# A change to a kernel

A Trainium2 kernel in raw Bass. Each change is traced through the code before it is run; then its result is given, and at the end why.

## The inputs

From the reference program:

~~~python
kernel_name = 'mk_dlrm_tower_d1_rec_r8_f53d0b'
~~~

The reference program's inputs, by name, type and shape:

~~~text
dense_ctx: float32 [2048, 16]
ids: int32 [2048, 40]
tbl_0: float32 [12500, 32]
tbl_1: float32 [1000, 32]
tbl_2: float32 [12500, 32]
tbl_3: float32 [12500, 32]
tbl_4: float32 [1250, 32]
tbl_5: float32 [1250, 32]
tbl_6: float32 [12500, 32]
tbl_7: float32 [1250, 32]
tbl_8: float32 [12500, 32]
tbl_9: float32 [1000, 32]
tbl_10: float32 [12500, 32]
tbl_11: float32 [125000, 32]
tbl_12: float32 [125000, 32]
tbl_13: float32 [125000, 32]
tbl_14: float32 [1000, 32]
tbl_15: float32 [1250, 32]
tbl_16: float32 [1250, 32]
tbl_17: float32 [1250, 32]
tbl_18: float32 [1250, 32]
tbl_19: float32 [1000, 32]
tbl_20: float32 [125000, 32]
tbl_21: float32 [125000, 32]
tbl_22: float32 [12500, 32]
tbl_23: float32 [125000, 32]
tbl_24: float32 [1000, 32]
tbl_25: float32 [12500, 32]
tbl_26: float32 [1000, 32]
tbl_27: float32 [1250, 32]
tbl_28: float32 [12500, 32]
tbl_29: float32 [1000, 32]
tbl_30: float32 [12500, 32]
tbl_31: float32 [1000, 32]
tbl_32: float32 [1000, 32]
tbl_33: float32 [12500, 32]
tbl_34: float32 [12500, 32]
tbl_35: float32 [1000, 32]
tbl_36: float32 [1250, 32]
tbl_37: float32 [12500, 32]
tbl_38: float32 [1250, 32]
tbl_39: float32 [1000, 32]
W_top1: float32 [796, 512]
b_top1: float32 [512]
W_top2: float32 [512, 256]
b_top2: float32 [256]
W_top3: float32 [256, 1]
L0_rec_W: float32 [780, 32, 32]
~~~

## The kernel

This version passes the check below.

~~~python
import numpy as np
import concourse.bass as bass
from concourse import mybir
from contextlib import ExitStack
FP32 = mybir.dt.float32
FP32R = mybir.dt.float32r
INT32 = mybir.dt.int32
ALU = mybir.AluOpType
ACT = mybir.ActivationFunctionType
P = 128
BATCH, FIELDS, DIM = 2048, 40, 32
DENSE, HID1, HID2 = 16, 512, 256
PAIRS = FIELDS * (FIELDS - 1) // 2
HALVES = 2
TB = HALVES * P
TILES = BATCH // TB
PER = P // DIM
STAGES = FIELDS // PER
LEFTS = FIELDS - 1
GROUPS = [(c, m) for c in range(STAGES) for m in range(c + 1)]
NG = len(GROUPS)
GROUPS_BEFORE = [c * (c + 1) // 2 for c in range(STAGES + 1)]
Z_SLOTS = P // (PER * PER)
Z_BLOCKS = -(-NG // Z_SLOTS)
SCRATCH = 4096
PROD_SLOTS = 3
TURNS = 3
def lefts(c, m):
    return [i for i in range(PER * m, PER * m + PER) if i < PER * c + PER - 1]
def first_stage(i):
    return (i + 1) // PER
def chunk_at(i, c):
    return sum(STAGES - first_stage(x) for x in range(i)) + c - first_stage(i)
CHUNKS = chunk_at(LEFTS - 1, STAGES - 1) + 1
def pair(i, j):
    return i * FIELDS - i * (i + 1) // 2 + j - i - 1
def new_lefts(c):
    return [i for i in range(PER * c - 1, PER * c + PER - 1) if i >= 0]
PE_BATCHES = 4
BATCH_ORDER = [0, 4, 5, 1, 6, 2, 7, 3, 8, 9]
def pieces(c):
    width = STAGES - c
    parts = -(-width // PER)
    cuts = [width * x // parts for x in range(parts + 1)]
    return [(i, a, b - a) for i in new_lefts(c) for a, b in zip(cuts, cuts[1:])]
PIECES = [(c, *piece) for c in range(PE_BATCHES) for piece in pieces(c)]
PIECES_TO = [sum(x[0] <= c for x in PIECES) for c in range(PE_BATCHES)]
def jobs_of(first, last):
    jobs = {k: [] for k in range(NG)}
    if first:
        for p, (c, *_) in enumerate(PIECES[PIECES_TO[0]:], PIECES_TO[0]):
            at = (p - PIECES_TO[c - 1]) * c // len(pieces(c))
            jobs[GROUPS_BEFORE[c - 1] + at].append(("piece", p, 0))
    for c in range(1, STAGES if last else STAGES + 1):
        for x in range(TURNS):
            m = min(c - 1, x + 1) if c < STAGES else STAGES - 1 - TURNS + x
            jobs[GROUPS_BEFORE[c - 1] + m].append(("turn", c, x))
    for t in range(Z_BLOCKS - 1):
        for m in range(HID1 // P):
            jobs[Z_SLOTS * (t + 1) + 3 + m].append(("hid1", t, m))
    if not first:
        for m in range(HID1 // P):
            jobs[2 + m].append(("hid1", Z_BLOCKS - 1, m))
        for k, job in ((14, ("hid2", 0, 0)), (15, ("hid2", 0, 1)), (19, ("hid2", 1, 0)),
                       (20, ("hid2", 1, 1)), (25, ("out", 0, 0))):
            jobs[k].append(job)
    return jobs
JOBS = {(first, last): jobs_of(first, last) for first, last in ((True, False), (False, False), (False, True))}
TAIL = HID2 // P + 1
def z_rows():
    rows = np.full((P, Z_BLOCKS), PAIRS + DENSE, np.int32)
    for k, (c, m) in enumerate(GROUPS):
        for i in lefts(c, m):
            for s in range(PER):
                if PER * c + s > i:
                    rows[P // PER * (i % PER) + PER * (k % Z_SLOTS) + s, k // Z_SLOTS] = pair(i, PER * c + s)
    for d in range(DENSE):
        rows[P // PER * (d // PER) + PER * (Z_SLOTS - 1) + d % PER, Z_BLOCKS - 1] = PAIRS + d
    return rows
def constants():
    ones = np.zeros((P, Z_SLOTS, P // PER), np.float32)
    for p in range(P):
        for r in range(Z_SLOTS):
            ones[p, r, PER * r + p // DIM] = 1.0
    copy2 = np.zeros((PER, DIM, PER + 2, DIM), np.float32)
    for e in range(DIM):
        copy2[:, e, 2:4, e] = 1.0
    return {"ident": np.eye(P, dtype=np.float32), "ones": ones, "z_rows": z_rows(),
            "copy2": copy2.reshape(P, (PER + 2) * DIM)}
def dlrm_tower_kernel(nc, ids, tables, dense, w_pairs, w_top1, b_top1, w_top2, b_top2, w_top3,
                      ident_in, ones_in, z_rows_in, copy2_in, out):
    ids_v = ids.rearrange("(t h p) f -> p t h f", p=P, h=HALVES)
    dense_v = dense.rearrange("(t h p) (a d) -> t h p a d", p=P, h=HALVES, a=PER)
    out_v = out.rearrange("(t b) o -> t o b", b=TB)
    w2_v = w_top2.rearrange("(t p) n -> p t n", p=P)
    w_v = w_pairs.rearrange("k e f -> e k f")
    ctx = ExitStack()
    with ctx:
        def sb(name, shape, dt=FP32):
            return ctx.enter_context(nc.sbuf_tensor(name, shape, dt))
        def pb(name, shape):
            return ctx.enter_context(nc.psum_tensor(name, shape, FP32))
        def sem(name):
            return ctx.enter_context(nc.semaphore(name))
        w_split = sb("w_split", [P, CHUNKS, P], FP32R)
        w1 = sb("w1", [P, Z_BLOCKS, HID1])
        w3 = sb("w3", [P, HID2 // P])
        b1 = sb("b1", [P, HID1 // P])
        b2 = sb("b2", [P, HID2 // P])
        ident = sb("ident_sb", [P, P])
        ones = sb("ones_sb", [P, Z_SLOTS, P // PER])
        rows_sb = sb("rows_sb", [P, Z_BLOCKS], INT32)
        ids_all = sb("ids_all", [P, TILES, HALVES, FIELDS], INT32)
        wide = (STAGES * P, (STAGES - PE_BATCHES) * P, (STAGES - PE_BATCHES - 1) * P)
        with nc.sbuf_tensor("w_raw0", [P, wide[0]], FP32) as raw0:
            pass
        w_lo0 = sb("w_lo0", [P, wide[0]], FP32R)
        w_raw = [raw0] + [sb(f"w_raw{x}", [P, wide[x]]) for x in (1, 2)]
        with nc.sbuf_tensor("w_hi0", [P, wide[0]], FP32R) as hi0:
            pass
        h2_y = sb("h2_y", [P, wide[0]])
        w_hi = [hi0] + [sb(f"w_hi{x}", [P, wide[x]], FP32R) for x in (1, 2)]
        copy2 = sb("copy2_sb", [P, (PER + 2) * DIM], FP32R)
        ids_now = sb("ids_now", [P, HALVES, FIELDS], INT32)
        rows = sb("rows", [P, STAGES, HALVES, PER * DIM])
        hilo = sb("hilo", [P, 2, HALVES * PER, 2, 2, DIM], FP32R)
        stack = sb("stack", [P, LEFTS, TB], FP32R)
        right = sb("right", [P, 2, TB])
        prod = sb("prod", [P, PROD_SLOTS, PER, TB])
        dense_pad = sb("dense_pad", [P, HALVES, PER, P // PER])
        z = sb("z", [P, 2, TB])
        h1 = w_raw[0][:, 0:HID1 // P * TB].rearrange("p (m b) -> p m b", b=TB)
        h2 = h2_y[:, 0:HID2 // P * TB].rearrange("p (m b) -> p m b", b=TB)
        y = h2_y[0:1, HID2 // P * TB:HID2 // P * TB + TB]
        w2 = [w_raw[1 + x][:, 0:2 * HID2].rearrange("p (t n) -> p t n", n=HID2) for x in range(2)]
        copy2_raw = prod[:, 0, 0, 0:(PER + 2) * DIM]
        t_ps = [pb(f"t_ps{s}", [P, PER, TB]) for s in range(2)]
        z_ps = pb("z_ps", [P, 2, TB])
        h1_ps = pb("h1_ps", [P, HID1 // P, TB])
        piece_ps = [h1_ps[:, 2 * x:2 * x + 2, :].rearrange("p m b -> p (m b)") for x in range(2)]
        aux_ps = pb("aux_ps", [P, 2, TB])
        ids_loaded = sem("ids_loaded")
        consts_loaded = sem("consts_loaded")
        mlp_loaded = sem("mlp_loaded")
        rows_loaded = sem("rows_loaded")
        w1_zeroed = sem("w1_zeroed")
        w1_loaded = sem("w1_loaded")
        raw_zeroed = sem("raw_zeroed")
        dense_zeroed = sem("dense_zeroed")
        dense_loaded = sem("dense_loaded")
        copy2_loaded = sem("copy2_loaded")
        copy2_ready = sem("copy2_ready")
        raw_loaded = [sem(f"raw_loaded{x}") for x in range(3)]
        lo_placed = [None] + [sem(f"lo_placed{x}") for x in (1, 2)]
        hi_placed = [None] + [sem(f"hi_placed{x}") for x in (1, 2)]
        piece_filled = sem("piece_filled")
        piece_taken = sem("piece_taken")
        w_hi_made = sem("w_hi_made")
        w_lo_made = sem("w_lo_made")
        ids_copied = sem("ids_copied")
        stages_begun = sem("stages_begun")
        gathered = [sem(f"gathered{c}") for c in range(STAGES)]
        hi_ready = sem("hi_ready")
        hilo_ready = sem("hilo_ready")
        turned = sem("turned")
        turn_taken = sem("turn_taken")
        t_ready = sem("t_ready")
        prod_ready = sem("prod_ready")
        prod_used = sem("prod_used")
        z_whole = sem("z_whole")
        z_taken = sem("z_taken")
        z_used = sem("z_used")
        h1_taken = sem("h1_taken")
        tail_filled = sem("tail_filled")
        tail_taken = sem("tail_taken")
        y_free = sem("y_free")
        y_stored = sem("y_stored")
        block = ctx.enter_context(nc.Block())
        CONSTS, MLP_LOADS = 2, 5
        STAGE_INC = 16 * PER * HALVES
        STAGE_TURNS = STAGES * TURNS
        def slot(c):
            return 0 if c < PE_BATCHES else 1 + (c - PE_BATCHES) % 2
        def before(c):
            return [x for x in range(c) if slot(x) == slot(c)]
        def batch(c):
            for i in new_lefts(c):
                q = i + 1 - PER * c
                yield i, q, slice(q * DIM, (q + 1) * DIM)
        def raw_loads(c):
            return sum(16 * len(new_lefts(x)) for x in before(c) + [c])
        def placed(c):
            return 2 * raw_loads(c)
        def made(c):
            return BATCH_ORDER.index(c) + 1
        @block.sync
        def _(sp):
            sp.dma_start(ids_all[:, :, :, :], ids_v).then_inc(ids_loaded, 16)
            def load_batch(c):
                for i, q, at in batch(c):
                    sp.dma_start(
                        w_raw[slot(c)][at, q * DIM:(STAGES - c) * P].rearrange("e (k f) -> e k f", f=DIM),
                        w_v[:, pair(i, i + 1):pair(i, i + 1) + FIELDS - 1 - i, :],
                    ).then_inc(raw_loaded[slot(c)], 16)
            def place_batch(c):
                sp.wait_ge(w_lo_made, made(c))
                for part, of, to in ((1, w_raw[slot(c)][:, :], lo_placed),
                                     (0, w_hi[slot(c)][:, :].bitcast(FP32), hi_placed)):
                    for i, _, at in batch(c):
                        for q in (2 * part, 2 * part + 1):
                            sp.dma_start(w_split[q * DIM:(q + 1) * DIM, chunk_at(i, c):
                                                 chunk_at(i, STAGES - 1) + 1, :].bitcast(FP32),
                                         of[at, 0:(STAGES - c) * P].rearrange("p (c x) -> p c x", x=P),
                                         ).then_inc(to[slot(c)], 16)
            def load_dense(n):
                for h in range(HALVES):
                    sp.dma_start(dense_pad[:, h, :, P // PER - PER:P // PER],
                                 dense_v[n, h]).then_inc(dense_loaded, 16)
            sp.wait_ge(raw_zeroed, 1)
            load_batch(0)
            load_batch(PE_BATCHES)
            load_batch(PE_BATCHES + 1)
            sp.wait_ge(dense_zeroed, 1)
            load_dense(0)
            for c in range(PE_BATCHES, STAGES):
                place_batch(c)
                if c - PE_BATCHES + 1 < PE_BATCHES:
                    sp.wait_ge(raw_zeroed, 2 + c - PE_BATCHES)
                    load_batch(c - PE_BATCHES + 1)
                if c + 2 < STAGES:
                    sp.wait_ge(lo_placed[slot(c)], placed(c))
                    load_batch(c + 2)
            for x, c in enumerate((STAGES - 2, STAGES - 1)):
                sp.wait_ge(lo_placed[slot(c)], placed(c))
                sp.dma_start(w2[slot(c) - 1], w2_v[:, 2 * (slot(c) - 1):2 * slot(c), :]).then_inc(mlp_loaded, 16)
            with sp.Fori(1, TILES) as n:
                sp.wait_ge(z_whole, n)
                load_dense(n)
                sp.wait_ge(tail_taken, n * TAIL)
                sp.dma_start(out_v[n - 1], y).then_inc(y_stored, 16)
                sp.wait_ge(y_stored, n * 16)
                sp.sem_inc(y_free, 1)
            sp.wait_ge(tail_taken, TILES * TAIL)
            sp.dma_start(out_v[TILES - 1], y).then_inc(y_stored, 16)
            sp.wait_ge(y_stored, 16 * TILES)
        @block.gpsimd
        def _(pool):
            pool.wait_ge(ids_loaded, 16)
            def copy_ids(n, half):
                fields = slice(half * FIELDS // 2, (half + 1) * FIELDS // 2)
                nc.gpsimd.tensor_copy(ids_now[:, :, fields], ids_all[:, n, :, fields]).then_inc(ids_copied, 1)
                pool.wait_ge(ids_copied, n * 2 + half + 1)
            def tile(n, first):
                for c in range(STAGES):
                    if c in (0, 2):
                        half = c // 2
                        if not first:
                            for x in range(half * STAGES // 2, (half + 1) * STAGES // 2):
                                pool.wait_ge(gathered[x], n * STAGE_INC)
                        copy_ids(n, half)
                    if not first:
                        pool.wait_ge(turned, n * STAGE_TURNS + TURNS * (c + 1) - STAGE_TURNS)
                    pool.sem_inc(stages_begun, 1)
                    for f in range(PER):
                        for h in range(HALVES):
                            field = PER * c + f
                            nc.gpsimd.indirect_dma_start(
                                rows[:, c, h, f * DIM:(f + 1) * DIM], None, tables[field],
                                bass.IndirectOffsetOnAxis(ap=ids_now[:, h, field:field + 1], axis=0),
                            ).then_inc(gathered[c], 16)
                    if first and c == 2:
                        pool.wait_ge(rows_loaded, 16)
                        pool.wait_ge(w1_zeroed, 1)
                        for t in range(Z_BLOCKS):
                            nc.gpsimd.indirect_dma_start(
                                w1[:, t, :], None, w_top1,
                                bass.IndirectOffsetOnAxis(ap=rows_sb[:, t:t + 1], axis=0),
                                bounds_check=PAIRS + DENSE - 1, oob_is_err=False,
                            ).then_inc(w1_loaded, 16)
            tile(0, True)
            with pool.Fori(1, TILES) as n:
                tile(n, False)
        @block.scalar
        def _(act):
            act.dma_start(ident[:, :], ident_in).then_inc(consts_loaded, 16)
            act.dma_start(ones[:, :, :], ones_in).then_inc(consts_loaded, 16)
            act.dma_start(copy2_raw, copy2_in).then_inc(copy2_loaded, 16)
            act.dma_start(rows_sb[:, :], z_rows_in).then_inc(rows_loaded, 16)
            def load_mlp():
                with nc.allow_non_contiguous_dma(reason="a few columns of 128 values"):
                    act.dma_start(w3[:, :], w_top3.rearrange("(t p) o -> p (t o)", p=P)).then_inc(mlp_loaded, 16)
                    act.dma_start(b1[:, :], b_top1.rearrange("(t p) -> p t", p=P)).then_inc(mlp_loaded, 16)
                    act.dma_start(b2[:, :], b_top2.rearrange("(t p) -> p t", p=P)).then_inc(mlp_loaded, 16)
            def weights_hi(c):
                act.wait_ge(raw_loaded[slot(c)], raw_loads(c))
                if slot(c) and before(c):
                    act.wait_ge(hi_placed[slot(c)], placed(before(c)[-1]))
                cols = slice(0, (STAGES - c) * P)
                nc.scalar.activation(w_hi[slot(c)][:, cols], w_raw[slot(c)][:, cols],
                                     ACT.Copy).then_inc(w_hi_made, 1)
            def take_piece(p):
                c, i, first, chunks = PIECES[p]
                at = chunk_at(i, c) + first
                act.wait_ge(piece_filled, p + 1)
                nc.scalar.activation(w_split[:, at:at + chunks, :].rearrange("p c x -> p (c x)"),
                                     piece_ps[p % 2][:, 0:chunks * P], ACT.Copy).then_inc(piece_taken, 1)
            def rows_hi(n, c, fresh):
                act.wait_ge(gathered[c % STAGES], n * STAGE_INC + STAGE_INC * (1 + c // STAGES))
                if not fresh:
                    act.wait_ge(turned, n * STAGE_TURNS + TURNS * (c - 1))
                src = rows[:, c % STAGES].rearrange("p h (f e) -> p (h f) e", e=DIM)
                nc.scalar.activation(hilo[:, c % 2, :, :, 0, :],
                                     src.unsqueeze(2).to_broadcast([P, HALVES * PER, 2, DIM]),
                                     ACT.Copy).then_inc(hi_ready, 1)
            def take_turn(n, c, x, fresh):
                act.wait_ge(turned, n * STAGE_TURNS + TURNS * c + x + 1)
                if x < TURNS - 1:
                    i = PER * (c % STAGES) + 2 * x
                    wide = min(2, LEFTS - i)
                    nc.scalar.activation(stack[:, i:i + wide, :], aux_ps[:, 0:wide, :],
                                         ACT.Copy).then_inc(turn_taken, 1)
                else:
                    if not fresh:
                        act.wait_ge(prod_ready, n * NG + (GROUPS_BEFORE[c - 1] if c else
                                                          GROUPS_BEFORE[STAGES - 1] - NG))
                    nc.scalar.activation(right[:, c % 2, :], aux_ps[:, 0, :],
                                         ACT.Copy).then_inc(turn_taken, 1)
            def take_z(n, first, t):
                if t < Z_BLOCKS - 1:
                    act.wait_ge(prod_used, n * NG + Z_SLOTS * (t + 1))
                else:
                    act.wait_ge(z_whole, n + 1)
                if t >= 2:
                    act.wait_ge(z_used, n * Z_BLOCKS + t - 1)
                elif not first:
                    act.wait_ge(z_used, n * Z_BLOCKS)
                nc.scalar.activation(z[:, t % 2, :], z_ps[:, 0, :], ACT.Copy).then_inc(z_taken, 1)
            def take_h1(n):
                act.wait_ge(z_used, n * Z_BLOCKS)
                for m in range(HID1 // P):
                    last = nc.scalar.activation(h1[:, m, :], h1_ps[:, m, :], ACT.Relu, bias=b1[:, m:m + 1])
                last.then_inc(h1_taken, 1)
            def take_tail(n, kind, m):
                act.wait_ge(tail_filled, n * TAIL + (m + 1 if kind == "hid2" else TAIL) - TAIL)
                if kind == "hid2":
                    nc.scalar.activation(h2[:, m, :], aux_ps[:, 0, :], ACT.Relu,
                                         bias=b2[:, m:m + 1]).then_inc(tail_taken, 1)
                else:
                    act.wait_ge(y_free, n)
                    nc.scalar.activation(y, aux_ps[0:1, 0, :], ACT.Copy).then_inc(tail_taken, 1)
            def tile(n, first, last):
                if not first:
                    take_z(n - 1, False, Z_BLOCKS - 1)
                for k, (c, m) in enumerate(GROUPS):
                    if first and m == 0 and c + 1 < PE_BATCHES:
                        weights_hi(c + 1)
                    if m == 0 and not (last and c == STAGES - 1):
                        rows_hi(n, c + 1, fresh=first and c == 0)
                    for kind, x, y_ in JOBS[first, last][k]:
                        if kind == "piece":
                            take_piece(x)
                        elif kind == "turn":
                            take_turn(n, x, y_, fresh=first and x == 1)
                        elif kind == "hid1" and x == Z_BLOCKS - 1 and y_ == HID1 // P - 1:
                            take_h1(n)
                        elif kind == "out" or (kind == "hid2" and y_ == 1):
                            take_tail(n, kind, x)
                    if k > 0 and k % Z_SLOTS == 0:
                        take_z(n, first, k // Z_SLOTS - 1)
                    if first and m == 0 and PE_BATCHES + 2 + c < STAGES:
                        weights_hi(PE_BATCHES + 2 + c)
            act.wait_ge(copy2_loaded, 16)
            nc.scalar.activation(copy2[:, :], copy2_raw, ACT.Copy).then_inc(copy2_ready, 1)
            weights_hi(0)
            weights_hi(PE_BATCHES)
            for p in range(PIECES_TO[0]):
                take_piece(p)
            weights_hi(PE_BATCHES + 1)
            rows_hi(0, 0, fresh=True)
            load_mlp()
            for x in range(TURNS):
                take_turn(0, 0, x, fresh=True)
            tile(0, True, False)
            act.wait_ge(mlp_loaded, 16 * MLP_LOADS)
            with act.Fori(1, TILES - 1) as n:
                tile(n, False, False)
            tile(TILES - 1, False, True)
            take_z(TILES - 1, False, Z_BLOCKS - 1)
            take_h1(TILES)
            for kind, m in [("hid2", m) for m in range(HID2 // P)] + [("out", 0)]:
                take_tail(TILES, kind, m)
        @block.vector
        def _(dve):
            nc.vector.memset(w_raw[0][0:DIM, P:STAGES * P], 0.0)
            for x in range(3):
                last = nc.vector.memset(w_raw[x][:, 0:P], 0.0)
            last.then_inc(raw_zeroed, 1)
            nc.vector.memset(dense_pad[:, :, :, :], 0.0).then_inc(dense_zeroed, 1)
            dve.sem_inc(y_free, 1)
            def zero_again(c):
                dve.wait_ge(piece_filled, PIECES_TO[c - 1])
                nc.vector.memset(w_raw[0][:, 0:P], 0.0).then_inc(raw_zeroed, 1)
            def weights_lo(c):
                dve.wait_ge(w_hi_made, made(c))
                cols = slice(0, (STAGES - c) * P)
                raw = w_raw[slot(c)][:, cols]
                nc.vector.tensor_tensor(w_lo0[:, cols] if c < PE_BATCHES else raw, raw,
                                        w_hi[slot(c)][:, cols].bitcast(FP32),
                                        ALU.subtract).then_inc(w_lo_made, 1)
            def rows_lo(n, c):
                dve.wait_ge(hi_ready, n * STAGES + c + 1)
                src = rows[:, c % STAGES].rearrange("p h (f e) -> p (h f) e", e=DIM)
                nc.vector.tensor_tensor(hilo[:, c % 2, :, :, 1, :],
                                        src.unsqueeze(2).to_broadcast([P, HALVES * PER, 2, DIM]),
                                        hilo[:, c % 2, :, :, 0, :].bitcast(FP32),
                                        ALU.subtract).then_inc(hilo_ready, 1)
            def tile(n, first, last):
                for k, (c, m) in enumerate(GROUPS):
                    if m == 0:
                        dve.wait_ge(turn_taken, n * STAGE_TURNS + TURNS * (c + 1))
                    g = len(lefts(c, m))
                    dve.wait_ge(t_ready, n * NG + k + 1)
                    if k >= PROD_SLOTS:
                        dve.wait_ge(prod_used, n * NG + k + 1 - PROD_SLOTS)
                    elif k == 0 and not first:
                        dve.wait_ge(prod_used, n * NG)
                    nc.vector.tensor_tensor(
                        prod[:, k % PROD_SLOTS, 0:g, :], t_ps[k % 2][:, 0:g, :],
                        right[:, c % 2, :].unsqueeze(1).to_broadcast([P, g, TB]),
                        ALU.mult).then_inc(prod_ready, 1)
                    if first and m == 0 and c + 1 < PE_BATCHES:
                        weights_lo(c + 1)
                    if m == 0 and not (last and c == STAGES - 1):
                        rows_lo(n, c + 1)
                    if first and m == 0 and PE_BATCHES + 2 + c < STAGES:
                        weights_lo(PE_BATCHES + 2 + c)
                    if first and m == c and c + 2 < PE_BATCHES:
                        zero_again(c + 2)
            weights_lo(0)
            weights_lo(PE_BATCHES)
            weights_lo(PE_BATCHES + 1)
            rows_lo(0, 0)
            zero_again(1)
            nc.vector.memset(w1[:, :, :], 0.0).then_inc(w1_zeroed, 1)
            tile(0, True, False)
            with dve.Fori(1, TILES - 1) as n:
                tile(n, False, False)
            tile(TILES - 1, False, True)
        @block.tensor
        def _(pe):
            def fill_piece(p):
                c, i, first, chunks = PIECES[p]
                q = i + 1 - PER * c
                at, cols = slice(q * DIM, (q + 1) * DIM), slice(first * P, (first + chunks) * P)
                if p == 0 or PIECES[p - 1][0] != c:
                    pe.wait_ge(w_lo_made, made(c))
                if p >= 2:
                    pe.wait_ge(piece_taken, p - 1)
                to = piece_ps[p % 2][:, 0:chunks * P]
                nc.tensor.matmul(to, copy2[at, 2 * DIM:(PER + 2) * DIM], w_hi[0][at, cols],
                                 start=True, stop=False, tile_position=(q * DIM, 0))
                nc.tensor.matmul(to, copy2[at, 0:P], w_lo0[at, cols],
                                 start=False, stop=True, tile_position=(q * DIM, 0),
                                 ).then_inc(piece_filled, 1)
            def transform(n, first, k):
                c, m = GROUPS[k]
                if m == 0:
                    pe.wait_ge(turn_taken, n * STAGE_TURNS + TURNS * c + TURNS - 1)
                    if first:
                        if c < PE_BATCHES:
                            pe.wait_ge(piece_taken, PIECES_TO[c])
                        else:
                            pe.wait_ge(lo_placed[slot(c)], placed(c))
                            pe.wait_ge(hi_placed[slot(c)], placed(c))
                if k >= 2:
                    pe.wait_ge(prod_ready, n * NG + k - 1)
                elif not first:
                    pe.wait_ge(prod_ready, n * NG)
                for i in lefts(c, m):
                    last = nc.tensor.matmul(t_ps[k % 2][:, i % PER, :], w_split[:, chunk_at(i, c), :],
                                            stack[:, i, :], start=True, stop=True)
                last.then_inc(t_ready, 1)
            def sum_products(n, first, k):
                c, m = GROUPS[k]
                t, z_slot = divmod(k, Z_SLOTS)
                pe.wait_ge(prod_ready, n * NG + k + 1)
                if z_slot == 0 and not (first and t == 0):
                    pe.wait_ge(z_taken, n * Z_BLOCKS + t)
                in_block = range(Z_SLOTS * t, min(Z_SLOTS * t + Z_SLOTS, NG))
                for i in lefts(c, m):
                    a = i % PER
                    at = [x for x in in_block if len(lefts(*GROUPS[x])) > a]
                    last = nc.tensor.matmul(
                        z_ps[a * DIM:(a + 1) * DIM, 0, :], ones[:, z_slot, :], prod[:, k % PROD_SLOTS, a, :],
                        start=(k == at[0]), stop=(k == at[-1] and t < Z_BLOCKS - 1),
                        tile_position=(0, a * DIM))
                last.then_inc(prod_used, 1)
            def add_dense(n):
                pe.wait_ge(dense_loaded, n * 16 * HALVES + 16 * HALVES)
                for h in range(HALVES):
                    for a in range(PER):
                        last = nc.tensor.matmul(
                            z_ps[a * DIM:(a + 1) * DIM, 0, h * P:(h + 1) * P],
                            dense_pad[:, h, a, :], ident[:, :], start=False, stop=(h == HALVES - 1),
                            tile_position=(0, a * DIM))
                last.then_inc(z_whole, 1)
            def turn(n, c, x):
                pe.wait_ge(hilo_ready, n * STAGES + c + 1)
                src_c, i = c % STAGES, PER * (c % STAGES) + 2 * x
                if x < TURNS - 1:
                    for d in range(min(2, LEFTS - i)):
                        for h in range(HALVES):
                            src = hilo[:, c % 2, h * PER + 2 * x + d].rearrange("p r q e -> p (r q e)")
                            last = nc.tensor.transpose(aux_ps[:, d, h * P:(h + 1) * P],
                                                       src.bitcast(FP32), ident[:, :])
                else:
                    for h in range(HALVES):
                        last = nc.tensor.transpose(aux_ps[:, 0, h * P:(h + 1) * P],
                                                   rows[:, src_c, h, :], ident[:, :])
                last.then_inc(turned, 1)
            def hid1(t, m):
                return nc.tensor.matmul(h1_ps[:, m, :], w1[:, t, m * P:(m + 1) * P], z[:, t % 2, :],
                                        start=(t == 0 and m % 2 == 0), stop=(t == Z_BLOCKS - 1),
                                        skip_group_check=True)
            def hid2(m, half):
                for t in (2 * half, 2 * half + 1):
                    last = nc.tensor.matmul(aux_ps[:, 0, :], w2[half][:, t % 2, m * P:(m + 1) * P], h1[:, t, :],
                                            start=(t == 0), stop=(t == HID1 // P - 1))
                return last
            def out_row():
                for t in range(HID2 // P):
                    last = nc.tensor.matmul(aux_ps[0:1, 0, :], w3[:, t:t + 1], h2[:, t, :],
                                            start=(t == 0), stop=(t == HID2 // P - 1))
                return last
            def first_layer(n, first, t, m):
                if m == 0:
                    if first and t == 0:
                        pe.wait_ge(w1_loaded, 16 * Z_BLOCKS)
                    pe.wait_ge(z_taken, n * Z_BLOCKS + t + 1)
                    if t == 0 and not first:
                        pe.wait_ge(h1_taken, n)
                last = hid1(t, m)
                if m == HID1 // P - 1:
                    last.then_inc(z_used, 1)
            def tail(n, kind, m, half):
                if kind == "hid2":
                    if m == 0 and half == 0:
                        pe.wait_ge(h1_taken, n)
                    elif half == 0:
                        pe.wait_ge(tail_taken, n * TAIL + m - TAIL)
                    last = hid2(m, half)
                    if half == 1:
                        last.then_inc(tail_filled, 1)
                else:
                    pe.wait_ge(tail_taken, n * TAIL - 1)
                    out_row().then_inc(tail_filled, 1)
            def tile(n, first, last_tile):
                tail_before = False
                taken = 0
                for k, (c, m) in enumerate(GROUPS):
                    transform(n, first, k)
                    if k >= 2:
                        sum_products(n, first, k - 2)
                    elif k == 0 and not first:
                        sum_products(n - 1, False, NG - 1)
                        add_dense(n - 1)
                    for kind, x, y_ in JOBS[first, last_tile][k]:
                        if kind == "piece":
                            fill_piece(x)
                        elif kind == "turn":
                            pe.wait_ge(turn_taken, n * STAGE_TURNS + TURNS * x + y_)
                            if tail_before:
                                pe.wait_ge(tail_taken, n * TAIL + taken - TAIL)
                                tail_before = False
                            turn(n, x, y_)
                        elif kind == "hid1":
                            if x == Z_BLOCKS - 1:
                                pe.wait_ge(z_taken, n * Z_BLOCKS)
                                last = hid1(x, y_)
                                if y_ == HID1 // P - 1:
                                    last.then_inc(z_used, 1)
                            else:
                                first_layer(n, first, x, y_)
                        else:
                            if not tail_before:
                                turns = sum(j[0] == "turn" for kk in range(k + 1)
                                            for j in JOBS[first, last_tile][kk])
                                pe.wait_ge(turn_taken, n * STAGE_TURNS + TURNS + turns)
                            tail(n, kind, x, y_)
                            tail_before = True
                            taken = x + 1 if kind == "hid2" else TAIL
                sum_products(n, first, NG - 2)
            pe.wait_ge(consts_loaded, 16 * CONSTS)
            pe.wait_ge(copy2_ready, 1)
            for p in range(PIECES_TO[0]):
                fill_piece(p)
            for x in range(TURNS):
                if x:
                    pe.wait_ge(turn_taken, x)
                turn(0, 0, x)
            tile(0, True, False)
            pe.wait_ge(mlp_loaded, 16 * MLP_LOADS)
            with pe.Fori(1, TILES - 1) as n:
                tile(n, False, False)
            tile(TILES - 1, False, True)
            sum_products(TILES - 1, False, NG - 1)
            add_dense(TILES - 1)
            pe.wait_ge(z_taken, TILES * Z_BLOCKS)
            for m in range(HID1 // P):
                last = hid1(Z_BLOCKS - 1, m)
            last.then_inc(z_used, 1)
            pe.wait_ge(turn_taken, TILES * STAGE_TURNS)
            for m in range(HID2 // P):
                for half in range(2):
                    tail(TILES, "hid2", m, half)
            tail(TILES, "out", 0, 0)
def kernel(**inputs):
    import concourse.bacc as bacc
    from concourse.bass_utils import run_bass_kernel_spmd
    nc = bacc.Bacc("TRN2", target_bir_lowering=False, num_devices=1, dynamic_dma_scratch_size=SCRATCH)
    names = ["ids"] + [f"tbl_{f}" for f in range(FIELDS)] + [
        "dense_ctx", "L0_rec_W", "W_top1", "b_top1", "W_top2", "b_top2", "W_top3"]
    arrays = {f"in_{name}": np.ascontiguousarray(inputs[name]) for name in names}
    arrays |= {f"const_{name}": a for name, a in constants().items()}
    args = [nc.dram_tensor(name, a.shape, mybir.dt.from_np(a.dtype), kind="ExternalInput").ap()
            for name, a in arrays.items()]
    out = nc.dram_tensor("out", (BATCH, 1), FP32, kind="ExternalOutput").ap()
    dlrm_tower_kernel(nc, args[0], args[1:1 + FIELDS], *args[1 + FIELDS:], out)
    r = run_bass_kernel_spmd(nc, [arrays], core_ids=[0])
    return r.results[0]["out"]
~~~

## The check

Each version is built for the chip and then run in the instruction-level simulator with its race detector on. The run must end, and the outputs must be finite and agree with the reference within bounds. A version can fail by a data race, a semaphore race, a deadlock, NaN or inf, wrong values, a read of memory that it has not written, or a refusal by the build. The simulator fills memory that was never written with NaN and refuses most reads of bytes that still belong to an earlier tile. The race detector takes semaphore waits and drains, with what follows from them, as order. Queue order serves between TensorE's matmuls and transposes, except in the row-tile case below; on another engine it does not order a compute instruction's write after an earlier compute instruction's read, whatever the distance. It also counts as data races, when nothing orders them, two engines on one PSUM bank and 32-partition quadrant, reads included; two matmuls from different row tiles of one tiling mode into one bank and quadrant; and two Pool instructions in which different Q7 cores both read or both write the same 16 partitions, the cores being counted from each operand's start partition. A wait on an engine's compute instruction covers its earlier compute instructions. Most reads of SBUF or PSUM bytes last written under another tensor's name are refused, padding included.

## Change 1, to the kernel above

~~~diff
--- before.py
+++ after.py
@@ -22,7 +22,7 @@
 GROUPS_BEFORE = [c * (c + 1) // 2 for c in range(STAGES + 1)]
 Z_SLOTS = P // (PER * PER)
 Z_BLOCKS = -(-NG // Z_SLOTS)
-SCRATCH = 4096
+SCRATCH = 3072
 PROD_SLOTS = 3
 TURNS = 3
 def lefts(c, m):
@@ -37,7 +37,14 @@
 def new_lefts(c):
     return [i for i in range(PER * c - 1, PER * c + PER - 1) if i >= 0]
 PE_BATCHES = 4
-BATCH_ORDER = [0, 4, 5, 1, 6, 2, 7, 3, 8, 9]
+BATCH_ORDER = [0, 4, 5, 1, 2, 6, 3, 7, 8, 9]
+PARTS_BEFORE = {0: 2, 1: 3}
+PARTS_AFTER = {0: 6, 1: 7, 3: 8, 6: 9}
+PREPARE = {2: (0, (1, 1, 2)), 3: (1, (3, 3, 4)), 4: (4, (6, 7, 8)), 5: (8, (11, 12, 13)),
+           6: (14, (17, 18, 19)), 7: (21, (24, 25, 26)), 8: (28, (32, 33, 34)), 9: (37, (41, 42, 43)),
+           STAGES: (45, (48, 49, 50)), STAGES + 1: (49, (52, 53, 54))}
+AHEAD = 2
+PARTS_AT = {at: c for c, (at, _) in PREPARE.items()}
 def pieces(c):
     width = STAGES - c
     parts = -(-width // PER)
@@ -48,13 +55,14 @@
 def jobs_of(first, last):
     jobs = {k: [] for k in range(NG)}
     if first:
-        for p, (c, *_) in enumerate(PIECES[PIECES_TO[0]:], PIECES_TO[0]):
-            at = (p - PIECES_TO[c - 1]) * c // len(pieces(c))
-            jobs[GROUPS_BEFORE[c - 1] + at].append(("piece", p, 0))
-    for c in range(1, STAGES if last else STAGES + 1):
-        for x in range(TURNS):
-            m = min(c - 1, x + 1) if c < STAGES else STAGES - 1 - TURNS + x
-            jobs[GROUPS_BEFORE[c - 1] + m].append(("turn", c, x))
+        for c, groups in ((2, (0,)), (3, (1, 2))):
+            for p in range(PIECES_TO[c - 1], PIECES_TO[c]):
+                at = groups[(p - PIECES_TO[c - 1]) * len(groups) // len(pieces(c))]
+                jobs[at].append(("piece", p, 0))
+    for c, (_, groups) in PREPARE.items():
+        if c < STAGES or not last:
+            for x, k in enumerate(groups):
+                jobs[k].append(("turn", c, x))
     for t in range(Z_BLOCKS - 1):
         for m in range(HID1 // P):
             jobs[Z_SLOTS * (t + 1) + 3 + m].append(("hid1", t, m))
@@ -107,7 +115,8 @@
         w3 = sb("w3", [P, HID2 // P])
         b1 = sb("b1", [P, HID1 // P])
         b2 = sb("b2", [P, HID2 // P])
-        ident = sb("ident_sb", [P, P])
+        ident_r = sb("ident_r", [P, P], FP32R)
+        ident = ident_r[:, :].bitcast(FP32)
         ones = sb("ones_sb", [P, Z_SLOTS, P // PER])
         rows_sb = sb("rows_sb", [P, Z_BLOCKS], INT32)
         ids_all = sb("ids_all", [P, TILES, HALVES, FIELDS], INT32)
@@ -125,7 +134,7 @@
         rows = sb("rows", [P, STAGES, HALVES, PER * DIM])
         hilo = sb("hilo", [P, 2, HALVES * PER, 2, 2, DIM], FP32R)
         stack = sb("stack", [P, LEFTS, TB], FP32R)
-        right = sb("right", [P, 2, TB])
+        right = sb("right", [P, 3, TB])
         prod = sb("prod", [P, PROD_SLOTS, PER, TB])
         dense_pad = sb("dense_pad", [P, HALVES, PER, P // PER])
         z = sb("z", [P, 2, TB])
@@ -134,6 +143,7 @@
         y = h2_y[0:1, HID2 // P * TB:HID2 // P * TB + TB]
         w2 = [w_raw[1 + x][:, 0:2 * HID2].rearrange("p (t n) -> p t n", n=HID2) for x in range(2)]
         copy2_raw = prod[:, 0, 0, 0:(PER + 2) * DIM]
+        ident_raw = prod[:, 0, 1, 0:P]
         t_ps = [pb(f"t_ps{s}", [P, PER, TB]) for s in range(2)]
         z_ps = pb("z_ps", [P, 2, TB])
         h1_ps = pb("h1_ps", [P, HID1 // P, TB])
@@ -176,9 +186,14 @@
         y_free = sem("y_free")
         y_stored = sem("y_stored")
         block = ctx.enter_context(nc.Block())
-        CONSTS, MLP_LOADS = 2, 5
+        MLP_LOADS = 5
         STAGE_INC = 16 * PER * HALVES
         STAGE_TURNS = STAGES * TURNS
+        def right_slot(c):
+            return 2 if c % STAGES == 1 else c % STAGES % 2
+        def right_before(c):
+            return {1: GROUPS_BEFORE[2] - NG, 0: GROUPS_BEFORE[9] - NG, 3: 0}.get(
+                c % STAGES, GROUPS_BEFORE[c % STAGES - 1]) + c // STAGES * NG
         def slot(c):
             return 0 if c < PE_BATCHES else 1 + (c - PE_BATCHES) % 2
         def before(c):
@@ -193,15 +208,15 @@
             return 2 * raw_loads(c)
         def made(c):
             return BATCH_ORDER.index(c) + 1
+        def load_batch(queue, c):
+            for i, q, at in batch(c):
+                queue.dma_start(
+                    w_raw[slot(c)][at, q * DIM:(STAGES - c) * P].rearrange("e (k f) -> e k f", f=DIM),
+                    w_v[:, pair(i, i + 1):pair(i, i + 1) + FIELDS - 1 - i, :],
+                ).then_inc(raw_loaded[slot(c)], 16)
         @block.sync
         def _(sp):
             sp.dma_start(ids_all[:, :, :, :], ids_v).then_inc(ids_loaded, 16)
-            def load_batch(c):
-                for i, q, at in batch(c):
-                    sp.dma_start(
-                        w_raw[slot(c)][at, q * DIM:(STAGES - c) * P].rearrange("e (k f) -> e k f", f=DIM),
-                        w_v[:, pair(i, i + 1):pair(i, i + 1) + FIELDS - 1 - i, :],
-                    ).then_inc(raw_loaded[slot(c)], 16)
             def place_batch(c):
                 sp.wait_ge(w_lo_made, made(c))
                 for part, of, to in ((1, w_raw[slot(c)][:, :], lo_placed),
@@ -217,19 +232,16 @@
                     sp.dma_start(dense_pad[:, h, :, P // PER - PER:P // PER],
                                  dense_v[n, h]).then_inc(dense_loaded, 16)
             sp.wait_ge(raw_zeroed, 1)
-            load_batch(0)
-            load_batch(PE_BATCHES)
-            load_batch(PE_BATCHES + 1)
+            load_batch(sp, 0)
+            load_batch(sp, PE_BATCHES)
+            load_batch(sp, PE_BATCHES + 1)
             sp.wait_ge(dense_zeroed, 1)
             load_dense(0)
             for c in range(PE_BATCHES, STAGES):
                 place_batch(c)
-                if c - PE_BATCHES + 1 < PE_BATCHES:
-                    sp.wait_ge(raw_zeroed, 2 + c - PE_BATCHES)
-                    load_batch(c - PE_BATCHES + 1)
                 if c + 2 < STAGES:
                     sp.wait_ge(lo_placed[slot(c)], placed(c))
-                    load_batch(c + 2)
+                    load_batch(sp, c + 2)
             for x, c in enumerate((STAGES - 2, STAGES - 1)):
                 sp.wait_ge(lo_placed[slot(c)], placed(c))
                 sp.dma_start(w2[slot(c) - 1], w2_v[:, 2 * (slot(c) - 1):2 * slot(c), :]).then_inc(mlp_loaded, 16)
@@ -282,7 +294,7 @@
                 tile(n, False)
         @block.scalar
         def _(act):
-            act.dma_start(ident[:, :], ident_in).then_inc(consts_loaded, 16)
+            act.dma_start(ident_raw, ident_in).then_inc(copy2_loaded, 16)
             act.dma_start(ones[:, :, :], ones_in).then_inc(consts_loaded, 16)
             act.dma_start(copy2_raw, copy2_in).then_inc(copy2_loaded, 16)
             act.dma_start(rows_sb[:, :], z_rows_in).then_inc(rows_loaded, 16)
@@ -304,6 +316,9 @@
                 act.wait_ge(piece_filled, p + 1)
                 nc.scalar.activation(w_split[:, at:at + chunks, :].rearrange("p c x -> p (c x)"),
                                      piece_ps[p % 2][:, 0:chunks * P], ACT.Copy).then_inc(piece_taken, 1)
+            def load_after_pieces(c):
+                act.wait_ge(raw_zeroed, c + 1)
+                load_batch(act, c)
             def rows_hi(n, c, fresh):
                 act.wait_ge(gathered[c % STAGES], n * STAGE_INC + STAGE_INC * (1 + c // STAGES))
                 if not fresh:
@@ -321,9 +336,8 @@
                                          ACT.Copy).then_inc(turn_taken, 1)
                 else:
                     if not fresh:
-                        act.wait_ge(prod_ready, n * NG + (GROUPS_BEFORE[c - 1] if c else
-                                                          GROUPS_BEFORE[STAGES - 1] - NG))
-                    nc.scalar.activation(right[:, c % 2, :], aux_ps[:, 0, :],
+                        act.wait_ge(prod_ready, n * NG + right_before(c))
+                    nc.scalar.activation(right[:, right_slot(c), :], aux_ps[:, 0, :],
                                          ACT.Copy).then_inc(turn_taken, 1)
             def take_z(n, first, t):
                 if t < Z_BLOCKS - 1:
@@ -352,34 +366,45 @@
                 if not first:
                     take_z(n - 1, False, Z_BLOCKS - 1)
                 for k, (c, m) in enumerate(GROUPS):
-                    if first and m == 0 and c + 1 < PE_BATCHES:
-                        weights_hi(c + 1)
-                    if m == 0 and not (last and c == STAGES - 1):
-                        rows_hi(n, c + 1, fresh=first and c == 0)
+                    if first and k in PARTS_BEFORE:
+                        weights_hi(PARTS_BEFORE[k])
+                    if k in PARTS_AT and not (last and PARTS_AT[k] >= STAGES):
+                        rows_hi(n, PARTS_AT[k], fresh=False)
                     for kind, x, y_ in JOBS[first, last][k]:
                         if kind == "piece":
                             take_piece(x)
+                            if x == PIECES_TO[2] - 1:
+                                load_after_pieces(3)
                         elif kind == "turn":
-                            take_turn(n, x, y_, fresh=first and x == 1)
+                            take_turn(n, x, y_, fresh=first and x == 3)
                         elif kind == "hid1" and x == Z_BLOCKS - 1 and y_ == HID1 // P - 1:
                             take_h1(n)
                         elif kind == "out" or (kind == "hid2" and y_ == 1):
                             take_tail(n, kind, x)
                     if k > 0 and k % Z_SLOTS == 0:
                         take_z(n, first, k // Z_SLOTS - 1)
-                    if first and m == 0 and PE_BATCHES + 2 + c < STAGES:
-                        weights_hi(PE_BATCHES + 2 + c)
-            act.wait_ge(copy2_loaded, 16)
+                    if first and k in PARTS_AFTER:
+                        weights_hi(PARTS_AFTER[k])
+            act.wait_ge(copy2_loaded, 32)
+            nc.scalar.activation(ident_r[:, :], ident_raw, ACT.Copy)
             nc.scalar.activation(copy2[:, :], copy2_raw, ACT.Copy).then_inc(copy2_ready, 1)
             weights_hi(0)
-            weights_hi(PE_BATCHES)
+            weights_hi(4)
             for p in range(PIECES_TO[0]):
                 take_piece(p)
-            weights_hi(PE_BATCHES + 1)
+            load_after_pieces(1)
+            weights_hi(5)
             rows_hi(0, 0, fresh=True)
             load_mlp()
             for x in range(TURNS):
                 take_turn(0, 0, x, fresh=True)
+            weights_hi(1)
+            rows_hi(0, 1, fresh=True)
+            for p in range(PIECES_TO[0], PIECES_TO[1]):
+                take_piece(p)
+            load_after_pieces(2)
+            for x in range(TURNS):
+                take_turn(0, 1, x, fresh=True)
             tile(0, True, False)
             act.wait_ge(mlp_loaded, 16 * MLP_LOADS)
             with act.Fori(1, TILES - 1) as n:
@@ -426,21 +451,24 @@
                         dve.wait_ge(prod_used, n * NG)
                     nc.vector.tensor_tensor(
                         prod[:, k % PROD_SLOTS, 0:g, :], t_ps[k % 2][:, 0:g, :],
-                        right[:, c % 2, :].unsqueeze(1).to_broadcast([P, g, TB]),
+                        right[:, right_slot(c), :].unsqueeze(1).to_broadcast([P, g, TB]),
                         ALU.mult).then_inc(prod_ready, 1)
-                    if first and m == 0 and c + 1 < PE_BATCHES:
-                        weights_lo(c + 1)
-                    if m == 0 and not (last and c == STAGES - 1):
-                        rows_lo(n, c + 1)
-                    if first and m == 0 and PE_BATCHES + 2 + c < STAGES:
-                        weights_lo(PE_BATCHES + 2 + c)
-                    if first and m == c and c + 2 < PE_BATCHES:
-                        zero_again(c + 2)
+                    if first and k in PARTS_BEFORE:
+                        weights_lo(PARTS_BEFORE[k])
+                    if k in PARTS_AT and not (last and PARTS_AT[k] >= STAGES):
+                        rows_lo(n, PARTS_AT[k])
+                    if first and k in PARTS_AFTER:
+                        weights_lo(PARTS_AFTER[k])
+                    if first and k == 0:
+                        zero_again(3)
             weights_lo(0)
-            weights_lo(PE_BATCHES)
-            weights_lo(PE_BATCHES + 1)
+            weights_lo(4)
+            zero_again(1)
+            weights_lo(5)
             rows_lo(0, 0)
-            zero_again(1)
+            weights_lo(1)
+            rows_lo(0, 1)
+            zero_again(2)
             nc.vector.memset(w1[:, :, :], 0.0).then_inc(w1_zeroed, 1)
             tile(0, True, False)
             with dve.Fori(1, TILES - 1) as n:
@@ -501,7 +529,7 @@
                     for a in range(PER):
                         last = nc.tensor.matmul(
                             z_ps[a * DIM:(a + 1) * DIM, 0, h * P:(h + 1) * P],
-                            dense_pad[:, h, a, :], ident[:, :], start=False, stop=(h == HALVES - 1),
+                            dense_pad[:, h, a, :], ident, start=False, stop=(h == HALVES - 1),
                             tile_position=(0, a * DIM))
                 last.then_inc(z_whole, 1)
             def turn(n, c, x):
@@ -511,12 +539,12 @@
                     for d in range(min(2, LEFTS - i)):
                         for h in range(HALVES):
                             src = hilo[:, c % 2, h * PER + 2 * x + d].rearrange("p r q e -> p (r q e)")
-                            last = nc.tensor.transpose(aux_ps[:, d, h * P:(h + 1) * P],
-                                                       src.bitcast(FP32), ident[:, :])
+                            last = nc.tensor.transpose(
+                                aux_ps[:, d, h * P:(h + 1) * P].bitcast(FP32R), src, ident_r[:, :])
                 else:
                     for h in range(HALVES):
                         last = nc.tensor.transpose(aux_ps[:, 0, h * P:(h + 1) * P],
-                                                   rows[:, src_c, h, :], ident[:, :])
+                                                   rows[:, src_c, h, :], ident)
                 last.then_inc(turned, 1)
             def hid1(t, m):
                 return nc.tensor.matmul(h1_ps[:, m, :], w1[:, t, m * P:(m + 1) * P], z[:, t % 2, :],
@@ -585,19 +613,20 @@
                             if not tail_before:
                                 turns = sum(j[0] == "turn" for kk in range(k + 1)
                                             for j in JOBS[first, last_tile][kk])
-                                pe.wait_ge(turn_taken, n * STAGE_TURNS + TURNS + turns)
+                                pe.wait_ge(turn_taken, n * STAGE_TURNS + TURNS * AHEAD + turns)
                             tail(n, kind, x, y_)
                             tail_before = True
                             taken = x + 1 if kind == "hid2" else TAIL
                 sum_products(n, first, NG - 2)
-            pe.wait_ge(consts_loaded, 16 * CONSTS)
+            pe.wait_ge(consts_loaded, 16)
             pe.wait_ge(copy2_ready, 1)
-            for p in range(PIECES_TO[0]):
-                fill_piece(p)
-            for x in range(TURNS):
-                if x:
-                    pe.wait_ge(turn_taken, x)
-                turn(0, 0, x)
+            for c in range(AHEAD):
+                for p in range(PIECES_TO[c - 1] if c else 0, PIECES_TO[c]):
+                    fill_piece(p)
+                for x in range(TURNS):
+                    if c or x:
+                        pe.wait_ge(turn_taken, TURNS * c + x)
+                    turn(0, c, x)
             tile(0, True, False)
             pe.wait_ge(mlp_loaded, 16 * MLP_LOADS)
             with pe.Fori(1, TILES - 1) as n:
~~~

### Trace

1. The diff, in order.
- `SCRATCH` 4096 → 3072: DMA scratch.
- `BATCH_ORDER` becomes `[0, 4, 5, 1, 2, 6, 3, 7, 8, 9]`; new tables `PARTS_BEFORE`, `PARTS_AFTER`, `PREPARE`, `AHEAD`, `PARTS_AT`.
- `jobs_of`: pieces of batch 2 go to group 0, of batch 3 to groups 1 and 2; turns follow `PREPARE`.
- `ident_r` (FP32R) replaces the identity, filled from `ident_raw` in `prod`.
- `right` has three slots, with `right_slot` and `right_before`.
- `load_batch` takes a queue; batches 1 to 3 move from SP to ACT through `load_after_pieces`.
- ACT, DVE and PE prologues and tile loops are reordered; transposes become FP32R; the tail waits use `AHEAD`.

2. Space. `right` grows by 256 × 4 = 1024 bytes per partition, and the scratch falls by 1024. `ident_r` is as large as the old identity. The sum does not grow.

3. Identity. Both `ident_raw` and `copy2_raw` loads increment `copy2_loaded`, and ACT waits for 32, the whole of both, so no partial count can pass. `ident_raw` is `prod[:, 0, 1, 0:128]` and `copy2_raw` is `prod[:, 0, 0, 0:192]`: disjoint. The activation into `ident_r` carries no increment, but the next one does (`copy2_ready`), and a wait on an engine's compute instruction covers its earlier compute instructions. PE waits `copy2_ready` 1 before its first transpose. `consts_loaded` now receives only `ones`: 16, as waited.

4. FP32R transposes: source, identity and output are all 4-byte FP32R, the output through a bitcast of `aux_ps`. The Trainium skill's PSUM page says a transpose writes its input dtype uncast, so the matched dtype is consistent. Nothing printed makes the build refuse it.

5. Does a `right` slot get overwritten early? Stages 0,2,4,6,8 use slot 0, stage 1 uses slot 2, and 3,5,7,9 use slot 1. Stage 2 waits `GROUPS_BEFORE[1]` = 1, the end of stage 0. Stage 3 waits n·55, the previous tile's stage 9. Stage 9 waits 36, the end of stage 7. c = 10 gives 45 − 55 + 55 = 45, the end of stage 8; c = 11 gives 3, the end of stage 1. Each is the last reader of its slot.

6. `stack` and `hilo`. c = 10 turns run at groups 48, 49, 50 and overwrite `stack[0..3]`, last read by group (9,0), k = 45; c = 11 at 52 to 54 overwrites `stack[4..7]`, last read at k = 46. PE's transposes follow those matmuls in its order, and ACT waits on `turned`. `rows_hi` for c waits 3(c−1) turns, covering stage c−2, the last user of `hilo` slot c % 2. At k = 8, c = 5 waits 12, which stage 3's turns at 3, 3, 4 supply.

7. Tail and `aux_ps`. At k = 14 the turns counted are 12, so the wait is n·30 + 6 + 12 = 18: stages 0 to 5 taken. At k = 25 it is 6 + 17 = 23, including turn (7,1) of the same group. These agree with ACT's order.

8. The order of hi and lo parts. ACT prologue: 0, 4, 5, 1. In the first tile k = 0 gives 2 (before) and 6 (after), k = 1 gives 3 and 7, k = 3 gives 8, k = 6 gives 9. That is `BATCH_ORDER`, so `made(2)` = 5 and `made(6)` = 6. DVE makes its lo parts in the same order.

9. Piece counts: batch 0 has 3 × 3 = 9, batch 1 4 × 3 = 12, batch 2 4 × 2 = 8, batch 3 4 × 2 = 8; `PIECES_TO` = [9, 21, 29, 37]. `load_after_pieces(c)` waits `raw_zeroed` c + 1. Increments come from the last of the opening `w_raw` memsets (1), then `zero_again(1)`, `(2)`, `(3)` giving 2, 3, 4.

10. Does the prologue wait close? ACT takes pieces 0 to 8, then waits `raw_zeroed` 2. DVE reaches `zero_again(1)` after `weights_lo(0)` and `weights_lo(4)`, both of whose hi parts ACT has already issued; it waits `piece_filled` 9, which PE supplies. For `load_after_pieces(2)`, ACT waits 3; DVE needs `weights_lo(5)`, `rows_lo(0, 0)`, `weights_lo(1)`, `rows_lo(0, 1)` first, all with ACT halves earlier on ACT's queue (`weights_hi(5)`, `rows_hi(0, 0)`, `weights_hi(1)`, `rows_hi(0, 1)`). `piece_filled` 21 is met too. The prologue runs.

11. Does the same hold for batch 3 in the first tile, k = 0? ACT's order there: `weights_hi(2)` (`w_hi_made` = 5), `rows_hi(0, 2)`, then the job loop takes pieces 21 to 28. On x = 28, `if x == PIECES_TO[2] - 1: load_after_pieces(3)`, which begins `act.wait_ge(raw_zeroed, c + 1)`, so 4. Only after the job loop comes `if first and k in PARTS_AFTER: weights_hi(PARTS_AFTER[k])`, that is `weights_hi(6)`, the sixth increment of `w_hi_made`.

12. DVE at k = 0: product of group 0, `weights_lo(2)` (waits 5, met), `rows_lo(0, 2)` (waits `hi_ready` 3, met), then `weights_lo(PARTS_AFTER[0])` = `weights_lo(6)`, which begins `dve.wait_ge(w_hi_made, made(c))`, so 6. Only after it stands `if first and k == 0: zero_again(3)`, the sole source of `raw_zeroed` 4.

13. Can another line break this? `raw_zeroed` is incremented nowhere else, and stands at 3. `w_hi_made` is incremented only by ACT's `weights_hi`, and stands at 5. ACT waits for `raw_zeroed` 4 before it can issue batch 6's hi part; DVE waits for that part before it can zero for 4. The Trainium skill's overview describes engines as separate instruction streams meeting only through semaphores, and both streams stop at their waits. The cycle is closed on every schedule. PE then also stops, short of `turn_taken`.

14. Weighing. The spaces, slots, identity load and tail counts close. The ACT–DVE cycle in group 0 of the first tile is certain and comes before any output. Some risk remains that the build objects first to the FP32R transposes or the scratch size, but no printed line shows that. The forecast is a hang: ACT at `raw_zeroed` ≥ 4, DVE at `w_hi_made` ≥ 6.

Verdict before the run: it deadlocks (chance of passing: 3 in 100).

### Result

The version deadlocked.

~~~text
DeadlockException: Deadlock detected!
simulate(): machine quiescent with 7 timeline(s) still parked — deadlock:
  Core 0: DVE waits for ACT, ACT waits for DVE.
  The program has branches, so an instruction said to be still to come may never run.
  Core 0: DVE is stuck at I-1514 (TensorTensor, kernel.py:432): w_hi_made (Sem120) is 5 and must be >= 6. ACT I-946 (Activation, kernel.py:311) would add 1, but comes 5 instructions after I-940, where ACT is stuck; 4 more instructions would add to it.
  Core 0: ACT is stuck at I-940 (DMACopy, kernel.py:213): raw_zeroed (Sem106) is 3 and must be >= 4. DVE I-1516 (Memset, kernel.py:427) would add 1, but comes 1 instruction after I-1514, where DVE is stuck.
  Core 0: PE is stuck at I-2392 (EventSemaphore, just before kernel.py:488): w_lo_made (Sem121) is 5 and must be >= 7. DVE I-1514 (TensorTensor, kernel.py:432) would add 1, but DVE is stuck at it; 4 more instructions would add to it.
  Core 0: PL is stuck at I-609 (EventSemaphore, just before kernel.py:279): turned (Sem136) is 6 and must be >= 9. PE I-2409 (Matmult, kernel.py:542) would add 1, but comes 13 instructions after I-2392, where PE is stuck; 83 more instructions would add to it.
  Core 0: SP is stuck at I-113 (DMACopy, kernel.py:226): w_lo_made (Sem121) is 5 and must be >= 6. DVE I-1514 (TensorTensor, kernel.py:432) would add 1, but DVE is stuck at it; 4 more instructions would add to it.
~~~

## Trying a fix

Steps 11 to 13 found this fault: DVE's w_hi_made 5 of 6 belongs to batch 6, and ACT's raw_zeroed 3 of 4 to batch 3. The repair must put `zero_again(3)` before `weights_lo(6)`; moving it on DVE keeps ACT's early load.

~~~diff
--- before.py
+++ after.py
@@ -458,8 +458,8 @@
                     if k in PARTS_AT and not (last and PARTS_AT[k] >= STAGES):
                         rows_lo(n, PARTS_AT[k])
+                    if first and k == 0:
+                        zero_again(3)
                     if first and k in PARTS_AFTER:
                         weights_lo(PARTS_AFTER[k])
-                    if first and k == 0:
-                        zero_again(3)
             weights_lo(0)
             weights_lo(4)
~~~

`zero_again(3)` then waits only for `piece_filled` 29, which PE reaches after `weights_lo(2)` and ACT's takes of batch 2. `raw_zeroed` 4 releases ACT, which issues `weights_hi(6)` and frees DVE. At group 1, batches 3 and 7 follow in the same order on both engines. The order of `w_lo_made` is unchanged and no space is added. What remains is a fault hidden behind the hang, above all in the FP32R transposes or a later wait. Chance of passing: 88 in 100.

The patched version passed the check.

The run confirms that the cycle is gone, and the check found no second fault behind it; the patched version was not run on a chip. The patch cures the fault by order alone: `weights_lo(6)` already depended, through ACT, on the fourth `raw_zeroed`. It gives up no part of the change. The forecast's "ACT's takes of batch 2" asks too much: piece 28 waits for `piece_taken` 27, so the takes of pieces 27 and 28 are not needed. Its "must" is too strong as well: by the code, issuing `load_after_pieces(3)` after `weights_hi(6)` on ACT would also break the cycle, at the price of the early load (not run).

## Why change 1 failed

Each engine runs its own stream in parallel and meets the others only through semaphores, so a wait that needs an instruction queued behind another engine's wait can never end if that wait needs one queued behind the first. The rule rests on the code and the Trainium skill's overview.

In the passing kernel SP waited on `raw_zeroed`, and it loaded batch 6 after waiting for only the second increment, so ACT could issue batch 6's hi part without the fourth. The waits are in the program, so a chip would hang too (not run).

The trace in hindsight. Steps 11 to 13 decided it. Recounted and right: `PIECES_TO` = [9, 21, 29, 37], the `right` waits 1, 36, 45 and 3, and the tail waits 18 and 23. Step 13's "PE then also stops, short of `turn_taken`" is false if it names PE's wait: PE stands at `w_lo_made` 5, needing 7 for batch 3's pieces, and the next `turn_taken` it needs, 6, is already there. Step 14's doubts about the build refusing the FP32R transposes or the scratch size are settled: the program was built and simulated, and the patched version keeps both. Step 1's "transposes become FP32R" is too broad: only those with `x < TURNS - 1` change, and the `rows` transposes stay FP32 with the bitcast `ident`.

To carry over. When a load and its wait move from one queue to another, list what each engine must issue before the awaited increment, and check that none of it needs an instruction the new waiter issues later, here in the k = 0 group of both loops.
